# A change to a kernel

A Trainium2 kernel in raw Bass. Each change is traced through the code before it is run; then its result is given, and at the end why.

## The inputs

From the reference program:

~~~python
kernel_name = 'mk_gnn_resnorm_d2_gnn_r32_d3fb3a'
~~~

The reference program's inputs, by name, type and shape:

~~~text
x: float32 [3125, 128]
src: int32 [103125]
dst: int32 [103125]
edge_attr_64: float32 [103125, 64]
edge_weight: float32 [103125]
L1_gnn_W_node: float32 [128, 128]
L1_gnn_W_edge: float32 [128, 64]
L1_gnn_a: float32 [4, 96]
~~~

## The kernel

This version passes the check below. Parts that the changes do not touch are left out, as marked.

~~~python
from contextlib import ExitStack
import numpy as np
import concourse.bass as bass
from concourse import mybir
F32, BF16, I32 = mybir.dt.float32, mybir.dt.bfloat16, mybir.dt.int32
ALU, ACT = mybir.AluOpType, mybir.ActivationFunctionType
AX = mybir.AxisListType
P = 128
N, D, E, DE = 3125, 128, 103125, 64
H, HD = 4, 32
NB = -(-N // P)
NL = N - (NB - 1) * P
# ... lines 13 to 20 left out
BT = 2 * NB + 1
BTP = BT + 1
HT = BTP // 2
SLOTS = P * NB * BT
REC = 8
# ... lines 26 to 28 left out
assert NG * SG == NT and RR <= P and BT == 51 and HT == 26
# ... lines 30 to 32 left out
EPS = 1e-5
MW = D + H + 1
# ... lines 35 to 43 stand in the diff
    g_x = [nc.dram_tensor(f"g_x{l}", (TBL, D), F32, kind="Internal").ap() for l in range(LAYERS + 1)]
# ... lines 45 to 50 stand in the diff
            return c.enter_context(nc.sbuf_tensor(name, shape, dt))
        def sem(name):
            return ctx.enter_context(nc.semaphore(name))
        ident = sb("ident", [P, P], F32)
        identb = sb("identb", [P, P], BF16)
        ones = sb("ones", [P, P], F32)
        zerob = sb("zerob", [P, BANK], BF16)
        iota_nt = sb("iota_nt", [P, P, BTP], BF16)
        iota_n = sb("iota_n", [P, P], F32)
# ... lines 60 to 78 left out
        with ExitStack() as c:
# ... lines 80 to 95 left out
            eaT = sb("eaT", [P, 2, BANK], F32, c)
        with ExitStack() as c:
            r3 = sb("r3", [P, 2, HT, REC], F32, c)
            oh_d, oh_s = sb("oh_d", [P, 2, P, HT], BF16, c), sb("oh_s", [P, 2, P, HT], BF16, c)
            oh_w = sb("oh_w", [P, 2, 3, P, HT], BF16, c)
            loc = sb("loc", [P, 2, 2, HT], BF16, c)
# ... lines 102 to 107 stand in the diff
            curT = sb("curT", [P, NP], F32, c)
# ... lines 109 to 119 stand in the diff
            dlT = sb("dlT", [P, 2, P], F32, c)
# ... lines 121 to 123 left out
            zs = sb("zs", [P, 3, BTP, H], F32, c)
# ... lines 125 to 136 stand in the diff
            g_att = sb("g_att", [P, NT, H], F32, c)
# ... lines 138 to 145 left out
            g_s = sb("g_s", [P, 4, H], F32, c)
# ... lines 147 to 163 stand in the diff
        ANY_LAYERS = [("spmm", g_x[l], g_x[l + 1], 2) for l in range(LAYERS)]
# ... lines 165 to 168 left out
        def _(sp):
# ... lines 170 to 206 left out
            sp.dma_start(slots[SLOTS:SLOTS + P, :], zrec[:, 0:REC]).then_inc(s["zeroed"], 16)
            with sp.Fori(1, NG // 2) as g2:
                for buf in range(2):
                    sp.wait_ge(s["eaT_ps"], (g2 * 2 + (buf - 1)) * -(-SH // BPB))
                    load_attr(g2 * 2 + buf, buf)
            sp.wait_ge(s["eaT_ps"], (NG - 2) * -(-SH // BPB))
            load_attr(NG - 1, 0, last=1)
            all_slots = slots[0:SLOTS, :].rearrange("(p t) f -> p (t f)", p=P)
            def fast_layers():
                sp.wait_ge(s["need_ready"], 1)
                sp.wait_ge(s["edge_done"], 2)
                with sp.Fori(0, NB) as j:
                    sp.wait_ge(s["landed"], sp.value_load(need[0:1, bass.ds(j, 1)], min_val=1, max_val=2 * NG))
                    sp.sem_inc(s["block_in"], 1)
                    for c in range(2):
                        sp.wait_ge(s[f"r3_free{c}"], j + 1)
                        n = HT if c == 0 else HT - 1
                        sp.dma_start(r3[:, c, 0:n, :].rearrange("p t f -> p (t f)"),
                                     all_slots[:, bass.ds(j * (BT * REC) + c * HT * REC, n * REC)])\
                            .then_inc(s["r3a" if c == 0 else "r3b"], 16)
                sp.wait_ge(s["adj_out"], 16 * NB)
                with sp.Fori(0, LAYERS * NB // RING) as r:
                    for u in range(RING):
                        sp.wait_ge(s[f"a_used{u}"], r + 1)
                        sp.dma_start(ablk[:, u, :], adj[bass.ds((r % (NB // RING)) * RING + u, 1), :, :]
                                     .rearrange("o p n -> (o p) n")).then_inc(s[f"a{u}"], 16)
            def any_layers():
# ... lines 234 to 239 left out
                for t in g_x + [g_h, g_max, g_sum]:
                    w = t.shape[1]
                    sp.dma_start(t.rearrange("(p r) w -> p r w", p=P), g_zero[:, 0:w].rearrange("p (o w) -> p o w", o=1)
                                 .broadcast_to([P, TBL // P, w])).then_inc(s["g_zeroed"], 16)
# ... lines 244 to 250 left out
            def any_attention():
# ... lines 252 to 255 left out
                sp.dma_start(g_num, g_sum[0:NP, :].rearrange("(b p) d -> p b d", p=P)).then_inc(s["g_fin"], 16)
# ... lines 257 to 269 stand in the diff
                fast_layers()
            with sp.Else():
                any_layers()
            with sp.If(plain):
                fast_attention()
            with sp.Else():
                any_attention()
            sp.wait_ge(s["y_sb"], 1)
            sp.dma_start(out[0:(NB - 1) * P, :].rearrange("(b p) d -> p b d", p=P), cur[:, 0:NB - 1, :])\
                .then_inc(s["outs"], 16)
            sp.dma_start(out[(NB - 1) * P:N, :], cur[0:NL, NB - 1, :]).then_inc(s["outs"], 16)
            sp.wait_ge(s["outs"], 32)
        @block.gpsimd
        def _(pool):
# ... lines 284 to 290 left out
            pool.memset(identb[:, :], 0.0).then_inc(c, 1)
# ... lines 292 to 314 left out
            def scatter(g, k):
                pool.tensor_copy(st_rec[:, k, :, :], rec[:, bass.ds(g * SG + k * SH, SH), :]).then_inc(s["staged"], 1)
                pool.tensor_copy(st_slot[:, k, :], slot_i[:, bass.ds(g * SG + k * SH, SH)]).then_inc(s["staged"], 1)
                pool.wait_ge(s["staged"], g * 4 + (2 * k + 2))
                pool.sem_inc(s["armed"], 1)
# ... lines 320 to 323 left out
            def fast_scatter():
# ... lines 325 to 327 left out
                with pool.Fori(1, NG) as g:
                    pool.wait_ge(s["rec_se"], g + 2)
                    for k in range(2):
                        pool.wait_ge(s[f"half{k}"], g * (16 * SH))
                        pool.sem_inc(s["landed"], 1)
                        scatter(g, k)
                for k in range(2):
                    pool.wait_ge(s[f"half{k}"], NG * 16 * SH)
                    pool.sem_inc(s["landed"], 1)
            def any_tiles(k):
                kind, table, result, gathers = passes[k]
                n0 = k * NT
                with pool.Fori(0, NT) as t:
                    pool.wait_ge(s["g_keys"], t + (n0 + 1))
                    pool.sem_inc(s["g_armed"], 1)
# ... lines 343 to 353 left out
                    pool.sem_inc(s["g_armed"], 1)
# ... lines 355 to 357 left out
                    pool.sem_inc(s["g_done"], 1)
            def any_layers():
# ... lines 360 to 369 left out
                pool.sem_inc(s["g_done"], 1)
# ... lines 371 to 373 left out
            def any_attention():
# ... lines 375 to 380 stand in the diff
                fast_scatter()
# ... lines 382 to 388 stand in the diff
        def _(pe):
            for u in range(RING):
                pe.sem_inc(s[f"a_used{u}"], 1)
# ... lines 392 to 439 left out
            with pe.Fori(1, NG // 2) as g2:
                for buf in range(2):
                    group(g2 * 2 + buf, buf, (g2 + 1) * 32)
            group(NG - 1, 0, NG // 2 * 32 + 48)
# ... lines 444 to 471 stand in the diff
                    for g, bs in enumerate(groups):
                        pe.matmul(bank[g][:, 0:len(bs) * P], zerob[:, 0:P], zerob[:, 0:len(bs) * P], start=True, stop=False)
                    with pe.Fori(0, NB // RING) as r:
                        for u in range(RING):
                            pe.wait_ge(s[f"a{u}"], (l * (NB // RING) + r + 1) * 16)
                            pe.wait_ge(s["stage_sb"], l * NB + r * RING + (u + 1))
                            for g, bs in enumerate(groups):
                                w = len(bs) * P
                                m = pe.matmul(bank[g][:, 0:w], stage[:, u, :], ablk[:, u, g * BANK:g * BANK + w],
# ... lines 481 to 485 left out
                    for g, bs in enumerate(groups):
                        pe.wait_ge(s["lay_sb"], l * len(groups) + (g + 1))
# ... lines 488 to 490 left out
            def any_tiles(k):
                kind = passes[k][0]
# ... lines 493 to 515 left out
            groups = banks_of(NB)
# ... lines 517 to 522 left out
            for b in range(NB):
                g, k = divmod(b, 3)
                if k == 0:
                    pe.wait_ge(s["x1T_sb"], len(groups))
# ... lines 527 to 529 left out
                              start=True, stop=True)
# ... lines 531 to 627 stand in the diff
                any_attention()
        @block.scalar
# ... lines 630 to 635 stand in the diff
            act.mul(wedge[:, :], ones[:, 0:2 * H], 0.0)
            act.drain()
            act.copy(wedge[0:DE, 0:H], bank[2][0:DE, 0:H])
            act.copy(wedge[DE:2 * DE, H:2 * H], bank[2][DE:2 * DE, 0:H])
            act.drain()
            act.nop().then_inc(s["wt_sb"], 1)
            NC = -(-SH // BPB)
            def group(g):
                for ci in range(NC):
                    act.wait_ge(s["eaT_ps"], g * NC + (ci + 1))
                    w = (min(SH, BPB * (ci + 1)) - BPB * ci) * P
                    act.copy(eaT[:, ci % 2, 0:w], bank[5 + ci % 2][:, 0:w]).then_inc(s["eaT_sb"], 1)
                act.wait_ge(s["se_ps"], g + 1)
                act.copy(rec[:, bass.ds(g * SG, SG), H:2 * H].rearrange("p (k u) f -> p u k f", k=2),
                         bank[7][:, 0:SH * 2 * H].rearrange("p (u k f) -> p u k f", k=2, f=H)).then_inc(s["rec_se"], 1)
            with act.Fori(0, NG // 2) as g2:
                for b in range(2):
                    group(g2 * 2 + b)
            group(NG - 1)
# ... lines 655 to 671 stand in the diff
                        for u in range(RING):
                            act.wait_ge(s[f"a_used{u}"], l * (NB // RING) + r + 1)
                            act.copy(stage[:, u, :], cur[:, bass.ds(r * RING + u, 1), :].rearrange("p o n -> p (o n)"))\
                                .then_inc(s["stage_sb"], 1)
                    for g, bs in enumerate(groups):
                        act.wait_ge(s["lay_ps"], l * len(groups) + (g + 1))
                        act.copy(curT[:, g * BANK:g * BANK + len(bs) * P], bank[g][:, 0:len(bs) * P]).then_inc(s["lay_sb"], 1)
            def any_attention():
                with act.Fori(0, NT) as t:
                    act.wait_ge(s["g_arg"], t + 1)
                    act.activation(g_s[:, 2, :], g_s[:, 1, :], ACT.Exp).then_inc(s["g_ex"], 1)
                act.wait_ge(s["g_fin"], 32)
                act.activation(g_e[:, :, :], g_m[:, :, :], ACT.Exp, scale=-1.0).then_inc(s["g_emn"], 1)
# ... lines 685 to 688 left out
            groups = banks_of(NB)
            act.wait_ge(s["rs_var"], 1)
            act.activation(st[:, 2, :], st[:, 1, :], ACT.Sqrt).then_inc(s["rs_std"], 1)
            for g, bs in enumerate(groups):
                act.wait_ge(s["x1T_ps"], g + 1)
                act.copy(curT[:, g * BANK:g * BANK + len(bs) * P], bank[g][:, 0:len(bs) * P]).then_inc(s["x1T_sb"], 1)
            W = D + 2 * H
            for g in range(-(-NB // 3)):
                n = min(NB, 3 * g + 3) - 3 * g
# ... lines 698 to 720 stand in the diff
                any_attention()
            act.wait_ge(s["rs_var"], 2)
            act.activation(st[:, 2, :], st[:, 1, :], ACT.Sqrt).then_inc(s["rs_std"], 1)
        @block.vector
        def _(dve):
            def norm(dest, a, part):
# ... lines 727 to 736 left out
                dve.tensor_reduce(var, dest, AX.X, ALU.add)
                dve.drain()
                dve.tensor_scalar(var, var, 1.0 / D, EPS, ALU.mult, ALU.add)
                dve.drain()
                dve.nop().then_inc(s["rs_var"], 1)
                dve.wait_ge(s["rs_std"], part)
                dve.reciprocal(st[:, 3, :], std)
# ... lines 744 to 750 stand in the diff
            dve.tensor_single_scalar(ti[:, 0, :], dst_i[:, :], 7, op=ALU.arith_shift_right)
# ... lines 752 to 756 left out
            dve.tensor_scalar(diag[:, :], ident[:, :], dstb[:, 0:1], None, ALU.mult)
# ... lines 758 to 797 left out
            dve.sem_inc(s["bad_sb"], 1)
# ... lines 799 to 826 left out
            dve.sem_inc(s["bad_sb"], 1)
# ... lines 828 to 844 left out
            dve.sem_inc(s["flag_ready"], 1)
# ... lines 846 to 872 left out
            def fast_layers():
# ... lines 874 to 877 left out
                def one_hots(j, c):
                    dve.wait_ge(s["r3a" if c == 0 else "r3b"], j * 16 + 16)
# ... lines 880 to 888 left out
                    dve.drain()
# ... lines 890 to 896 stand in the diff
                    for k in range(3):
                        dve.tensor_tensor(oh_w[:, c, k, :, :], oh_s[:, c, :, :], tall(wsp[:, c, k, :]), ALU.mult)
                    dve.drain()
                    dve.nop().then_inc(s["oh_ready"], 1)
                def add_diagonal(j):
                    dve.wait_ge(s["row_sb"], (j + 1) * len(banks_of(NB)))
                    dve.wait_ge(s["diag_ps"], j + 1)
# ... lines 904 to 906 left out
                    dve.nop().then_inc(s["row_add"], 1)
# ... lines 908 to 914 left out
                groups = banks_of(NB)
# ... lines 916 to 929 left out
            def any_tiles(k):
                kind = passes[k][0]
# ... lines 932 to 935 left out
                with dve.Fori(0, NT) as t:
# ... lines 937 to 943 left out
                    dve.sem_inc(s["g_keys"], 1)
# ... lines 945 to 960 left out
                    elif kind == "max":
                        row = g_att[:, bass.ds(t, 1), :].rearrange("p o h -> p (o h)")
# ... lines 963 to 972 left out
                    else:
# ... lines 974 to 976 left out
                        dve.sem_inc(s["g_arg"], 1)
# ... lines 978 to 984 left out
                    dve.sem_inc(s["g_msgs"], 1)
# ... lines 986 to 997 left out
                    dve.sem_inc(s["g_news"], 1)
# ... lines 999 to 1011 left out
            def any_attention():
# ... lines 1013 to 1016 left out
                dve.sem_inc(s["g_hx"], 1)
# ... lines 1018 to 1039 left out
            groups = banks_of(NB)
# ... lines 1041 to 1043 left out
            for k in range(3):
                dve.tensor_copy(hsp[:, :, k, :], hx[:, :, :])
                dve.drain()
                if k < 2:
# ... lines 1048 to 1083 stand in the diff
                dve.wait_ge(s["emn_sb"], j + 1)
                dve.tensor_scalar(den[:, 0, :], num[:, D + H:D + H + 1].broadcast_to([P, H]), -1.0, float(E), ALU.mult, ALU.add)
                dve.drain()
                dve.tensor_tensor(den[:, 1, :], den[:, 0, :], emn[:, par, :], ALU.mult)
                dve.drain()
                dve.tensor_tensor(den[:, 2, :], den[:, 1, :], num[:, D:D + H], ALU.add)
                dve.drain()
                dve.reciprocal(den[:, 3, :], den[:, 2, :])
                dve.drain()
                dve.tensor_tensor(acc[:, bass.ds(j, 1), :].rearrange("p o (h d) -> p (o h) d", h=H),
# ... lines 1094 to 1119 stand in the diff
                dve.tensor_tensor(keep[0:RH, :, 1:P], dlT[0:RH, :, 1:P], dlT[0:RH, :, 0:P - 1], ALU.is_equal)
                dve.tensor_tensor(endz[0:RH, :, 0:P - 1], dlT[0:RH, :, 1:P], dlT[0:RH, :, 0:P - 1], ALU.not_equal)
                dve.drain()
                dve.tensor_tensor_scan(run[0:RH, :, :].rearrange("p k n -> p (k n)"),
                                       keep[0:RH, :, :].rearrange("p k n -> p (k n)"), bank[7][0:RH, 0:2 * P],
                                       0.0, ALU.mult, ALU.max)
                dve.drain()
# ... lines 1127 to 1134 stand in the diff
                for k in range(3):
                    dve.tensor_copy(zsp[:, k, :, :], zs[:, k, :, :])
                    dve.drain()
                    if k < 2:
# ... lines 1139 to 1148 stand in the diff
                dve.drain()
                dve.tensor_tensor(mm[:, 1, :], mm[:, 0, :], msp[:, 0, :], ALU.subtract)
                dve.drain()
                dve.tensor_copy(msp[:, 1, :], mm[:, 1, :])
                dve.drain()
                dve.tensor_tensor(mm[:, 2, :], mm[:, 1, :], msp[:, 1, :], ALU.subtract)
                dve.drain()
# ... lines 1156 to 1186 stand in the diff
                fast_attention()
            with dve.Else():
                any_attention()
            dve.tensor_tensor(acc[:, :, :], acc[:, :, :], cur[:, :, :], ALU.add)
            dve.drain()
            norm(cur[:, :, :], acc[:, :, :], 2)
            dve.nop().then_inc(s["y_sb"], 1)
# ... lines 1194 to 1207 left out
~~~

## The check

Each version is built for the chip and then run in the instruction-level simulator with its race detector on. The run must end, and the outputs must be finite and agree with the reference within bounds. A version can fail by a data race, a semaphore race, a deadlock, NaN or inf, wrong values, a read of memory that it has not written, or a refusal by the build. The simulator fills memory that was never written with NaN and refuses most reads of bytes that still belong to an earlier tile.

## Change 1, to the kernel above

~~~diff
--- before.py
+++ after.py
@@ -35,9 +35,16 @@
 BANK = 512
 BPB = BANK // P
 RING = 5
+NQ = BTP // BPB
+TI = -(-HT // BPB)
+HR, MR = 3, 4
 assert NB % RING == 0
 def banks_of(n):
     return [list(range(s, min(s + BPB, n))) for s in range(0, n, BPB)]
+def before(n, ring):
+    if n >= ring:
+        return NQ + n - ring + 1
+    return max(m for m in range(NQ) if m % ring == n) + 1
 def build(nc, x, src, dst, edge_attr, edge_weight, w_node, w_edge, att, out):
     ctx = ExitStack()
     slots = nc.dram_tensor("slots", (SLOTS + P, REC), F32, kind="Internal").ap()
@@ -45,6 +52,7 @@
     g_h = nc.dram_tensor("g_h", (TBL, GW), F32, kind="Internal").ap()
     g_max = nc.dram_tensor("g_max", (TBL, H), F32, kind="Internal").ap()
     g_sum = nc.dram_tensor("g_sum", (TBL, MW), F32, kind="Internal").ap()
+    turned = nc.dram_tensor("turned", (NB, P, BTP, 2, P), BF16, kind="Internal").ap()
     adj = nc.dram_tensor("adj", (NB, P, NP), F32, kind="Internal").ap()
     with ctx:
         def sb(name, shape, dt, c=ctx):
@@ -102,6 +110,7 @@
             wsp = sb("wsp", [P, 2, 3, HT], BF16, c)
             wres = sb("wres", [P, 2, 2, HT], F32, c)
             arow = sb("arow", [P, NP], F32, c)
+            tb = sb("tb", [P, 2, HT, 2, P], BF16, c)
         with ExitStack() as c:
             ablk = sb("ablk", [P, RING, NP], F32, c)
             stage = sb("stage", [P, RING, D], F32, c)
@@ -109,11 +118,11 @@
         early.close()
         with ExitStack() as c:
             hsp = sb("hsp", [P, NB, 3, D + 2 * H], BF16, c)
-            r6 = sb("r6", [P, BTP, REC], F32, c)
-            loc6 = sb("loc6", [P, 2, BTP], BF16, c)
-            s6, d16 = sb("s6", [P, P, BTP], BF16, c), sb("d16", [P, P, BTP], BF16, c)
-            d6 = sb("d6", [P, 2, BTP, P], F32, c)
-            dT, sT = sb("dT", [P, BTP, P], BF16, c), sb("sT", [P, 2, BTP, P], BF16, c)
+            r6 = sb("r6", [P, 3, BTP, REC], F32, c)
+            loc6 = sb("loc6", [P, 3, BTP], BF16, c)
+            d16 = sb("d16", [P, P, BTP], BF16, c)
+            d6 = sb("d6", [P, MR, BPB, P], F32, c)
+            rT = sb("rT", [P, 3, BTP, 2, P], BF16, c)
             dlr = sb("dlr", [P, BTP, H], F32, c)
             sc = sb("sc", [P, BTP, H], F32, c)
             sc2 = sb("sc2", [P, BTP, H], F32, c)
@@ -125,12 +134,12 @@
             zsp = sb("zsp", [P, 3, BTP, H], BF16, c)
             mm = sb("mm", [P, 3, H], F32, c)
             msp = sb("msp", [P, 3, H], BF16, c)
-            emn = sb("emn", [P, 2, H], F32, c)
+            emn = sb("emn", [P, 3, H], F32, c)
             den = sb("den", [P, 4, H], F32, c)
             num = sb("num", [P, MW], F32, c)
             me = sb("me", [P, BTP, H], F32, c)
-            ex = sb("ex", [P, 2, BTP, H], F32, c)
-            msg = sb("msg", [P, 2, BPB, MW], F32, c)
+            ex = sb("ex", [P, 3, BTP, H], F32, c)
+            msg = sb("msg", [P, MR, BPB, MW], F32, c)
         with ExitStack() as c:
             sb("any_skip", [P, NB * D + TP * (REC + 1) + 2 * SH * (REC + 1) + RING * (NP + D) + NP], F32, c)
             g_src, g_dst = sb("g_src", [P, NT], I32, c), sb("g_dst", [P, NT], I32, c)
@@ -147,17 +156,19 @@
             g_m, g_e = sb("g_m", [P, NB, H], F32, c), sb("g_e", [P, NB, H], F32, c)
         g_num = ablk[:, 0:2, :].rearrange("p r n -> p (r n)")[:, 0:NB * MW].rearrange("p (b n) -> p b n", b=NB)
         hx = ablk[:, 0:2, :].rearrange("p r n -> p (r n)")[:, 0:NB * (D + 2 * H)].rearrange("p (b n) -> p b n", b=NB)
+        HG, MG = (0, 1, 3), (7, 4)
+        CUTS, DCUTS = (3, 6, 9), (2, 4, 7)
         bank = [ctx.enter_context(nc.psum_tensor(f"bank{i}", [P, BANK], F32)) for i in range(8)]
         names = """consts clears ld_idx ld_w ld_x zeroed ea0 ea1 first_ready base_ready ahead_bc
             ahead_ready base_ps wt_ps wt_sb eaT_ps eaT_sb se_ps se_free rec_se place_ready place_ps place_sb
             place_free rec_ready staged armed half0 half1 landed need_ready block_in upto_sb upto_ps edge_done
-            r3a r3b r3_free0 r3_free1 oh_ready oh_used0 row_ps row_free row_sb diag_ps row_add adj_out
+            r3a r3b r3_free0 r3_free1 oh_ready oh_used0 oh_used1 row_ps row_free row_sb diag_ps row_add adj_out
             a0 a1 a2 a3 a4 a_used0 a_used1 a_used2 a_used3 a_used4 stage_sb stage_free lay_ps lay_sb lay_T cur_sb
             x1_ready x1T_ps x1T_sb h_ps h_sb h_split
-            r6_in r6_free d6_ready s6_ready d16_ready tr_ps tr_sb at_ps at_sb atT_ps z_sb zT_ps zs_sb v_ps m_sb emn_sb mg_ps arg_sb ex_sb
+            r6_in rT_in r6_free d6_ready d6_read loc_ready d16_ready turn_ps turn_sb turn_out0 turn_out1 at_ps at_sb atT_ps z_sb zT_ps zs_sb v_ps m_sb emn_sb mg_ps arg_sb ex_sb
             flag_ready bad_sb bad_ps key_bc2 g_init g_ld g_zeroed g_x0 g_keys g_bc g_in0 g_in1 g_in2 g_in3 g_in4 g_armed g_msgs g_arg g_ex g_tot g_news g_out
             g_done g_back g_backed g_hx g_hr g_fin g_emn
-            hg_ps msg_sb msg_used num_free y_sb scattered outs rs_var rs_std""".split()
+            hg_ps msg_sb msg_used num_free y_sb outs rs_var rs_std""".split()
         s = {n: sem(n) for n in names}
         e_rows = lambda t: t[0:RF * RW].rearrange("(r w) -> r w", w=RW)
         e_rest = lambda t: t[RF * RW:E].rearrange("(r w) -> r w", r=1)
@@ -257,13 +268,22 @@
                 sp.dma_start(g_m[:, :, :], g_max[0:NP, :].rearrange("(b p) d -> p b d", p=P)).then_inc(s["g_fin"], 16)
             def fast_attention():
                 sp.wait_ge(s["h_split"], 1)
-                def load_r6(j, n):
+                def load(j, n, b, turns=True):
                     sp.wait_ge(s["r6_free"], n + 1)
-                    sp.dma_start(r6[:, 0:BT, :].rearrange("p t f -> p (t f)"),
+                    sp.wait_ge(s["d6_read"], n + 1)
+                    sp.dma_start(r6[:, b, 0:BT, :].rearrange("p t f -> p (t f)"),
                                  all_slots[:, bass.ds(j * (BT * REC), BT * REC)]).then_inc(s["r6_in"], 16)
-                with sp.Fori(0, NB) as j:
-                    load_r6(j, j)
-                load_r6(NB - 1, NB)
+                    if turns:
+                        sp.wait_ge(s["hg_ps"], (n + 1) * NQ)
+                        for c in range(2):
+                            sp.dma_start(rT[:, b, c * HT:(c + 1) * HT, :, :].rearrange("p t k n -> p (t k n)"),
+                                         turned[bass.ds(j, 1), :, c * HT:(c + 1) * HT, :, :]
+                                         .rearrange("o p t k n -> (o p) (t k n)")).then_inc(s["rT_in"], 16)
+                with sp.Fori(0, NB // 3) as i:
+                    for b in range(3):
+                        load(i * 3 + b, i * 3 + b, b)
+                load(NB - 1, NB - 1, 0)
+                load(NB - 1, NB, 1, turns=False)
             sp.wait_ge(s["flag_ready"], 1)
             plain = sp.value_load(flag[0:1, 0:1], min_val=0, max_val=1)
             with sp.If(plain):
@@ -375,6 +395,22 @@
                 pool.wait_ge(s["g_hr"], 16)
                 for k in range(LAYERS, len(passes)):
                     any_tiles(k)
+            def fast_attention():
+                def d6_items(j, b):
+                    pool.wait_ge(s["loc_ready"], j + 1)
+                    for q in range(NQ):
+                        pool.wait_ge(s["msg_used"], j * NQ + before(q, MR))
+                        for v in range(BPB):
+                            pool.tensor_scalar(d6[:, q % MR, v, :], iota_n[:, :], r6[:, b, BPB * q + v, 2:3], None,
+                                               ALU.is_equal).then_inc(s["d6_ready"], 1)
+                    pool.drain()
+                    pool.sem_inc(s["d6_read"], 1)
+                for _ in range(3):
+                    pool.sem_inc(s["d6_read"], 1)
+                with pool.Fori(0, NB // 3) as i:
+                    for b in range(3):
+                        d6_items(i * 3 + b, b)
+                d6_items(NB - 1, 0)
             pool.wait_ge(s["flag_ready"], 1)
             plain = pool.value_load(flag[0:1, 0:1], min_val=0, max_val=1)
             with pool.If(plain):
@@ -382,7 +418,7 @@
             with pool.Else():
                 any_layers()
             with pool.If(plain):
-                pool.sem_inc(s["scattered"], 1)
+                fast_attention()
             with pool.Else():
                 any_attention()
         @block.tensor
@@ -444,28 +480,43 @@
             def fast_layers():
                 groups = banks_of(NB)
                 pe.wait_ge(s["rec_se"], NG + 1)
+                NG7 = len(groups)
+                RB = 4
+                def turn(j, c):
+                    for k in range(TI):
+                        n = c * TI + k
+                        pe.wait_ge(s["turn_sb"], j * (2 * TI) + (n + 1))
+                        for u in range(BPB * k, min(HT, BPB * (k + 1))):
+                            for v, rows in enumerate((oh_d, oh_s)):
+                                w = (u - BPB * k) * 2 + v
+                                m = pe.transpose(bank[5 + n % 2][:, :].bitcast(BF16)[:, w * P:(w + 1) * P],
+                                                 rows[:, c, :, u], identb[:, :])
+                        m.then_inc(s["turn_ps"], 1)
                 with pe.Fori(0, NB) as j:
                     for i in range(NB):
+                        g = i // BPB
                         if i % BPB == 0:
-                            pe.wait_ge(s["row_free"], j * len(groups) + (i // BPB + 1))
+                            last = max(n for n in range(NG7) if n % RB == g) if g < RB else NG7 + g - RB
+                            pe.wait_ge(s["row_free"], j * NG7 + (last + 1))
                         n = 0
                         for t in (2 * i, 2 * i + 1):
                             c, u = divmod(t, HT)
                             if u == 0:
                                 pe.wait_ge(s["oh_ready"], j * 2 + (c + 1))
                             for k in range(3):
-                                m = pe.matmul(bank[i // BPB][:, i % BPB * P:(i % BPB + 1) * P], oh_d[:, c, :, u],
+                                m = pe.matmul(bank[g % RB][:, i % BPB * P:(i % BPB + 1) * P], oh_d[:, c, :, u],
                                               oh_w[:, c, k, :, u], start=(n == 0), stop=(n == 5))
                                 n += 1
-                        if i == groups[i // BPB][-1]:
+                        if i == groups[g][-1]:
                             m.then_inc(s["row_ps"], 1)
                         elif 2 * i + 1 == HT - 1:
-                            m.then_inc(s["oh_used0"], 1)
+                            turn(j, 0)
                     pe.wait_ge(s["row_add"], j + 1)
                     for k in range(3):
                         m = pe.matmul(bank[7][:, 0:P], oh_d[:, 1, :, BT - 1 - HT], oh_w[:, 1, k, :, BT - 1 - HT],
                                       start=(k == 0), stop=(k == 2))
                     m.then_inc(s["diag_ps"], 1)
+                    turn(j, 1)
                 with pe.Fori(0, LAYERS) as l:
                     pe.wait_ge(s["row_sb"], NB * len(groups))
                     pe.wait_ge(s["cur_sb"], l * len(groups) + 1)
@@ -531,97 +582,79 @@
                 if k == 2 or b == NB - 1:
                     m.then_inc(s["h_ps"], 1)
             pe.wait_ge(s["h_split"], 1)
-            NQ = BTP // BPB
             def block_rows(j):
                 return hsp[:, bass.ds(j, 1), :, :].rearrange("p o k n -> p (o k) n")
             def src_rows(t, j):
                 return hsp[:, t // 2, :, :] if t < BT - 1 else block_rows(j)
-            def turn(j, par, lo, hi):
-                for q in range(lo, hi):
-                    if q == 0:
-                        pe.wait_ge(s["s6_ready"], j + 1)
-                        pe.wait_ge(s["d16_ready"], j + 1)
-                    if q >= 2:
-                        pe.wait_ge(s["tr_sb"], j * (2 * NQ) + 2 * (q - 1))
-                    for k, rows in enumerate((d16, s6)):
-                        for v in range(BPB):
-                            m = pe.transpose(bank[q % 2][:, k * BANK // 2:(k + 1) * BANK // 2].bitcast(BF16)[:, v * P:(v + 1) * P],
-                                             rows[:, :, BPB * q + v], identb[:, :])
-                    m.then_inc(s["tr_ps"], 1)
-            def gather_h(j, par, q):
-                if q >= 2:
-                    pe.wait_ge(s["msg_sb"], j * NQ + (q - 1))
+            def gather_h(j, b, q):
+                pe.wait_ge(s["msg_sb"], (j * NQ + before(q, HR)) * 2)
                 for v in range(BPB):
                     t = BPB * q + v
                     if t < BT:
                         for k in range(3):
-                            m = pe.matmul(bank[3 + q % 2][:, v * P:(v + 1) * P], sT[:, par, t, :], src_rows(t, j)[:, k, 0:D],
-                                          start=(k == 0), stop=(k == 2))
+                            m = pe.matmul(bank[HG[q % HR]][:, v * P:(v + 1) * P], rT[:, b, t, 1, :],
+                                          src_rows(t, j)[:, k, 0:D], start=(k == 0), stop=(k == 2))
                 m.then_inc(s["hg_ps"], 1)
-            def sum_dst(j, par, q):
+            def sum_dst(j, b, q):
                 if q == 0:
                     pe.wait_ge(s["num_free"], j + 1)
-                    pe.wait_ge(s["d6_ready"], j + 1)
-                pe.wait_ge(s["msg_sb"], j * NQ + (q + 1))
+                pe.wait_ge(s["d6_ready"], (j * NQ + (q + 1)) * BPB)
+                pe.wait_ge(s["msg_sb"], (j * NQ + (NQ + q + 1)) * 2)
                 for v in range(BPB):
                     t = BPB * q + v
                     if t < BT:
-                        m = pe.matmul(bank[2][:, 0:MW], d6[:, par, t, :], msg[:, q % 2, v, :],
+                        m = pe.matmul(bank[2][:, 0:MW], d6[:, q % MR, v, :], msg[:, q % MR, v, :],
                                       start=(t == 0), stop=(t == BT - 1))
                 m.then_inc(s["msg_used"], 1)
-            def step(j, par, sums=True):
-                def sums_of(lo, hi):
-                    for q in range(lo, hi):
-                        if sums:
-                            if q < NQ:
-                                gather_h(j - 1, 1 - par, q)
-                            if q >= 1:
-                                sum_dst(j - 1, 1 - par, q - 1)
-                for part in range(6):
-                    turn(j, par, 2 * part, 2 * part + 2 if part < 5 else NQ)
-                    sums_of(part, part + 1)
+            def sums_of(j, b, lo, hi):
+                for q in range(lo, hi):
+                    if q < NQ:
+                        gather_h(j, b, q)
+                    if q >= HR - 1:
+                        sum_dst(j, b, q - (HR - 1))
+            def step(j, b, sums=True):
+                def sums_to(lo, hi):
+                    if sums:
+                        sums_of(j - 1, (b - 1) % 3, lo, hi)
+                pe.wait_ge(s["rT_in"], j * 32 + 32)
                 for t in range(BT):
-                    if t % BPB == 0:
-                        pe.wait_ge(s["tr_sb"], j * (2 * NQ) + (2 * (t // BPB) + 2))
                     o = bank[5 + t // 40][:, t % 40 * 3 * H:(t % 40 + 1) * 3 * H]
-                    pe.matmul(o, sT[:, par, t, :], src_rows(t, j)[:, :, D:D + H], start=True, stop=False)
-                    m = pe.matmul(o, dT[:, t, :], block_rows(j)[:, :, D + H:D + 2 * H], start=False, stop=True)
+                    pe.matmul(o, rT[:, b, t, 1, :], src_rows(t, j)[:, :, D:D + H], start=True, stop=False)
+                    m = pe.matmul(o, rT[:, b, t, 0, :], block_rows(j)[:, :, D + H:D + 2 * H], start=False, stop=True)
                 m.then_inc(s["at_ps"], 1)
-                sums_of(6, 7)
+                sums_to(0, CUTS[0])
                 pe.wait_ge(s["at_sb"], j + 1)
                 for k in range(2):
                     for n, a in enumerate((sc, dlr)):
                         m = pe.transpose(bank[7][0:HT * H, (2 * n + k) * P:(2 * n + k + 1) * P],
                                          a[:, k * HT:(k + 1) * HT, :].rearrange("p t h -> p (t h)"), ident[:, :])
                 m.then_inc(s["atT_ps"], 1)
-                sums_of(7, 9)
+                sums_to(CUTS[0], CUTS[1])
                 pe.wait_ge(s["z_sb"], j + 1)
                 for k in range(2):
                     m = pe.transpose(bank[7][:, k * HT * H:(k + 1) * HT * H], run[0:HT * H, k, :], ident[0:HT * H, 0:HT * H])
                 m.then_inc(s["zT_ps"], 1)
-                sums_of(9, 10)
+                sums_to(CUTS[1], CUTS[2])
                 pe.wait_ge(s["zs_sb"], j + 1)
+                pe.wait_ge(s["d16_ready"], j + 1)
                 for t in range(BT):
                     m = pe.matmul(bank[5 + t // 40][:, t % 40 * 3 * H:(t % 40 + 1) * 3 * H], d16[:, :, t],
                                   zsp[:, :, t, :], start=True, stop=True)
                 m.then_inc(s["v_ps"], 1)
-                sums_of(10, 12)
+                sums_to(CUTS[2], NQ + HR - 1)
                 pe.wait_ge(s["m_sb"], j + 1)
                 for t in range(BT):
-                    m = pe.matmul(bank[6 + t // 40][:, t % 40 * 3 * H:(t % 40 + 1) * 3 * H], dT[:, t, :],
+                    m = pe.matmul(bank[MG[t // 40]][:, t % 40 * 3 * H:(t % 40 + 1) * 3 * H], rT[:, b, t, 0, :],
                                   msp[:, :, :].rearrange("p k h -> p (k h)"), start=True, stop=True)
                 m.then_inc(s["mg_ps"], 1)
-                sums_of(12, NQ + 1)
             def fast_attention():
+                pe.sem_inc(s["hg_ps"], 3 * NQ)
+                pe.sem_inc(s["msg_used"], NQ)
                 step(0, 0, sums=False)
-                with pe.Fori(0, (NB - 1) // 2) as i:
-                    step(i * 2 + 1, 1)
-                    step(i * 2 + 2, 0)
-                for q in range(NQ + 1):
-                    if q < NQ:
-                        gather_h(NB - 1, 0, q)
-                    if q >= 1:
-                        sum_dst(NB - 1, 0, q - 1)
+                with pe.Fori(0, NB // 3) as i:
+                    for u in range(3):
+                        step(i * 3 + (u + 1), (u + 1) % 3)
+                sums_of(NB - 1, 0, 0, NQ + HR - 1)
             with pe.If(plain):
                 fast_attention()
             with pe.Else():
@@ -630,6 +663,7 @@
         def _(act):
             act.sem_inc(s["rec_se"], 1)
             act.sem_inc(s["row_free"], len(banks_of(NB)))
+            act.sem_inc(s["turn_sb"], 2)
             act.wait_ge(s["wt_ps"], 1)
             act.copy(wext[:, 0:D], bank[0][:, 0:D])
             act.copy(wext[:, D:D + 2 * H], bank[1][:, 0:2 * H])
@@ -655,17 +689,38 @@
             act.nop().then_inc(s["edge_done"], 1)
             def fast_layers():
                 groups = banks_of(NB)
-                with act.Fori(0, NB) as j:
+                NG7 = len(groups)
+                def turn(j, c, first):
+                    if not first:
+                        act.wait_ge(s[f"turn_out{c}"], j * 16)
+                    for k in range(TI):
+                        act.wait_ge(s["turn_ps"], j * (2 * TI) + (c * TI + k + 1))
+                        n = min(HT, BPB * (k + 1)) - BPB * k
+                        act.copy(tb[:, c, BPB * k:BPB * k + n, :, :].rearrange("p t k n -> p (t k n)"),
+                                 bank[5 + (c * TI + k) % 2][:, :].bitcast(BF16)[:, 0:n * 2 * P]).then_inc(s["turn_sb"], 1)
+                    act.drain()
+                    act.sem_inc(s[f"oh_used{c}"], 1)
+                    act.wait_ge(s["turn_sb"], j * (2 * TI) + ((c + 1) * TI + 2))
+                    act.dma_start(turned[bass.ds(j, 1), :, c * HT:(c + 1) * HT, :, :].rearrange("o p t k n -> (o p) (t k n)"),
+                                  tb[:, c, :, :, :].rearrange("p t k n -> p (t k n)")).then_inc(s[f"turn_out{c}"], 16)
+                def row(j, first=False):
+                    if not first:
+                        act.wait_ge(s["adj_out"], j * 16)
                     for g, bs in enumerate(groups):
-                        act.wait_ge(s["row_ps"], j * len(groups) + (g + 1))
-                        act.copy(arow[:, g * BANK:g * BANK + len(bs) * P], bank[g][:, 0:len(bs) * P])
+                        if g == HT // 2 // BPB:
+                            turn(j, 0, first)
+                        act.wait_ge(s["row_ps"], j * NG7 + (g + 1))
+                        act.copy(arow[:, g * BANK:g * BANK + len(bs) * P], bank[g % 4][:, 0:len(bs) * P])
                         act.drain()
                         act.nop().then_inc(s["row_free"], 1)
                         act.nop().then_inc(s["row_sb"], 1)
                     act.wait_ge(s["row_add"], j + 2)
                     act.dma_start(adj[bass.ds(j, 1), :, :].rearrange("o p n -> (o p) n"), arow[:, :])\
                         .then_inc(s["adj_out"], 16)
-                    act.wait_ge(s["adj_out"], j * 16 + 16)
+                    turn(j, 1, first)
+                row(0, first=True)
+                with act.Fori(1, NB) as j:
+                    row(j)
                 with act.Fori(0, LAYERS) as l:
                     act.wait_ge(s["cur_sb"], l * len(groups) + 1)
                     with act.Fori(0, NB // RING) as r:
@@ -698,23 +753,16 @@
                 act.wait_ge(s["h_ps"], g + 1)
                 act.copy(hx[:, 3 * g:3 * g + n, :].rearrange("p b n -> p (b n)"), bank[g % 8][:, 0:n * W]).then_inc(s["h_sb"], 1)
             act.wait_ge(s["h_split"], 1)
-            NQ = BTP // BPB
-            def step(j, par):
-                for q in range(NQ):
-                    act.wait_ge(s["tr_ps"], j * NQ + (q + 1))
-                    for k, rows in enumerate((dT[:, BPB * q:BPB * (q + 1), :], sT[:, par, BPB * q:BPB * (q + 1), :])):
-                        act.copy(rows.rearrange("p t n -> p (t n)"),
-                                 bank[q % 2][:, k * BANK // 2:(k + 1) * BANK // 2].bitcast(BF16)).then_inc(s["tr_sb"], 1)
-                act.copy(d6[:, par, :, :], d16[:, :, :].rearrange("p n t -> p t n")).then_inc(s["d6_ready"], 1)
+            def step(j, b):
                 act.wait_ge(s["m_sb"], j + 1)
-                act.activation(emn[:, par, :], mm[:, 0, :], ACT.Exp, scale=-1.0).then_inc(s["emn_sb"], 1)
+                act.activation(emn[:, b, :], mm[:, 0, :], ACT.Exp, scale=-1.0).then_inc(s["emn_sb"], 1)
                 act.wait_ge(s["arg_sb"], j + 1)
-                act.activation(ex[:, par, 0:BT, 0:H], me[:, 0:BT, :], ACT.Exp).then_inc(s["ex_sb"], 1)
+                act.activation(ex[:, b, 0:BT, 0:H], me[:, 0:BT, :], ACT.Exp).then_inc(s["ex_sb"], 1)
             def fast_attention():
                 step(0, 0)
-                with act.Fori(0, (NB - 1) // 2) as i:
-                    step(i * 2 + 1, 1)
-                    step(i * 2 + 2, 0)
+                with act.Fori(0, NB // 3) as i:
+                    for u in range(3):
+                        step(i * 3 + (u + 1), (u + 1) % 3)
             with act.If(plain):
                 fast_attention()
             with act.Else():
@@ -744,7 +792,7 @@
                 dve.drain()
                 dve.tensor_tensor(dest, a, wide(st[:, 3, :]), ALU.mult)
                 dve.drain()
-            for n in ("r3_free0", "r3_free1", "r6_free", "row_add", "num_free"):
+            for n in ("r3_free0", "r3_free1", "row_add", "num_free"):
                 dve.sem_inc(s[n], 1)
             dve.wait_ge(s["ld_idx"], 64)
             dve.wait_ge(s["consts"], 16)
@@ -890,7 +938,7 @@
                     dve.tensor_tensor(wres[:, c, 1, :], wres[:, c, 0, :], wsp[:, c, 1, :], ALU.subtract)
                     dve.drain()
                     dve.tensor_copy(wsp[:, c, 2, :], wres[:, c, 1, :])
-                    dve.wait_ge(s["oh_used0" if c == 0 else "diag_ps"], j)
+                    dve.wait_ge(s[f"oh_used{c}"], j)
                     dve.tensor_tensor(oh_s[:, c, :, :], iota_h, tall(loc[:, c, 0, :]), ALU.is_equal)
                     dve.tensor_tensor(oh_d[:, c, :, :], iota_h, tall(loc[:, c, 1, :]), ALU.is_equal)
                     dve.drain()
@@ -1048,36 +1096,33 @@
                     dve.tensor_tensor(hx[:, :, :], hx[:, :, :], hsp[:, :, k, :], ALU.subtract)
                     dve.drain()
             dve.nop().then_inc(s["h_split"], 1)
-            NQ = BTP // BPB
             RH = HT * H
-            def take_records(j):
+            def take_records(j, b):
                 dve.wait_ge(s["r6_in"], j * 16 + 16)
-                dve.tensor_copy(loc6[:, 0, :], r6[:, :, 1])
-                dve.tensor_copy(loc6[:, 1, :], r6[:, :, 2])
-                dve.tensor_copy(dlr[:, :, :], r6[:, :, 2:3].broadcast_to([P, BTP, H]))
-                dve.drain()
-            def one_hot(rows, local, ready):
-                dve.tensor_tensor(rows[:, :, :], iota_nt[:, :, :],
-                                  local.rearrange("p (o t) -> p o t", o=1).broadcast_to([P, P, BTP]), ALU.is_equal)\
-                    .then_inc(s[ready], 1)
+                dve.tensor_copy(loc6[:, b, :], r6[:, b, :, 2])
+                dve.tensor_copy(dlr[:, :, :], r6[:, b, :, 2:3].broadcast_to([P, BTP, H]))
+                dve.drain()
+                dve.sem_inc(s["loc_ready"], 1)
+            def one_hot(b):
+                dve.tensor_tensor(d16[:, :, :], iota_nt[:, :, :],
+                                  loc6[:, b, :].rearrange("p (o t) -> p o t", o=1).broadcast_to([P, P, BTP]),
+                                  ALU.is_equal).then_inc(s["d16_ready"], 1)
             def messages(j, par, lo, hi):
                 for q in range(lo, hi):
                     n = min(BT, BPB * (q + 1)) - BPB * q
                     if q == 0:
                         dve.wait_ge(s["ex_sb"], j + 1)
-                    dve.wait_ge(s["hg_ps"], j * NQ + (q + 1))
-                    if q >= 2:
-                        dve.wait_ge(s["msg_used"], j * NQ + (q - 1))
-                    dve.tensor_copy(msg[:, q % 2, 0:n, D:D + H], ex[:, par, BPB * q:BPB * q + n, :])
+                    dve.wait_ge(s["hg_ps"], j * NQ + (3 * NQ + q + 1))
+                    dve.wait_ge(s["msg_used"], j * NQ + before(q, MR))
+                    dve.tensor_copy(msg[:, q % MR, 0:n, D:D + H], ex[:, par, BPB * q:BPB * q + n, :])\
+                        .then_inc(s["msg_sb"], 1)
                     dve.tensor_tensor(
-                        msg[:, q % 2, 0:n, 0:D].rearrange("p t (h d) -> p t h d", h=H),
-                        bank[3 + q % 2][:, 0:n * P].rearrange("p (t h d) -> p t h d", h=H, d=HD),
+                        msg[:, q % MR, 0:n, 0:D].rearrange("p t (h d) -> p t h d", h=H),
+                        bank[HG[q % HR]][:, 0:n * P].rearrange("p (t h d) -> p t h d", h=H, d=HD),
                         ex[:, par, BPB * q:BPB * q + n, 0:H].rearrange("p t (h o) -> p t h o", o=1).broadcast_to([P, n, H, HD]),
-                        ALU.mult)
-                    dve.drain()
-                    dve.sem_inc(s["msg_sb"], 1)
+                        ALU.mult).then_inc(s["msg_sb"], 1)
             def finish(j, par):
-                dve.wait_ge(s["msg_used"], (j + 1) * NQ)
+                dve.wait_ge(s["msg_used"], (j + 2) * NQ)
                 dve.tensor_copy(num[:, :], bank[2][:, 0:MW])
                 dve.drain()
                 dve.sem_inc(s["num_free"], 1)
@@ -1094,26 +1139,25 @@
                                   num[:, 0:D].rearrange("p (h d) -> p h d", h=H),
                                   den[:, 3, :].rearrange("p (h o) -> p h o", o=1).broadcast_to([P, H, HD]), ALU.mult)
                 dve.drain()
-            def sum_parts(b):
-                for lo, hi, k in ((0, 40, b), (40, BT, b + 1)):
+            def sum_parts(b0, b1):
+                for lo, hi, k in ((0, 40, b0), (40, BT, b1)):
                     dve.tensor_reduce(sc2[:, lo:hi, :], bank[k][:, 0:(hi - lo) * 3 * H]
                                       .rearrange("p (t k h) -> p t h k", k=3, h=H), AX.X, ALU.add)
                 dve.drain()
-            def step(j, par, sums=True):
+            def step(j, b, sums=True):
                 def msgs(lo, hi):
                     if sums:
-                        messages(j - 1, 1 - par, lo, hi)
-                msgs(0, 6)
+                        messages(j - 1, (b - 1) % 3, lo, hi)
                 dve.wait_ge(s["at_ps"], j + 1)
-                sum_parts(5)
-                dve.tensor_tensor(sc2[:, 0:BT, :], sc2[:, 0:BT, :], r6[:, 0:BT, H:2 * H], ALU.add)
+                sum_parts(5, 6)
+                dve.tensor_tensor(sc2[:, 0:BT, :], sc2[:, 0:BT, :], r6[:, b, 0:BT, H:2 * H], ALU.add)
                 dve.drain()
                 dve.sem_inc(s["r6_free"], 1)
                 dve.scalar_tensor_tensor(out=sc[:, 0:BT, :], in0=sc2[:, 0:BT, :], scalar=0.2, in1=sc2[:, 0:BT, :],
                                          op0=ALU.mult, op1=ALU.max)
                 dve.drain()
                 dve.sem_inc(s["at_sb"], 1)
-                msgs(6, 7)
+                msgs(0, DCUTS[0])
                 dve.wait_ge(s["atT_ps"], j + 1)
                 dve.tensor_copy(dlT[0:RH, :, :].rearrange("p k n -> p (k n)"), bank[7][0:RH, 2 * P:4 * P])
                 dve.drain()
@@ -1127,8 +1171,8 @@
                 dve.tensor_tensor(run[0:RH, :, :], run[0:RH, :, :], endz[0:RH, :, :], ALU.mult)
                 dve.drain()
                 dve.sem_inc(s["z_sb"], 1)
-                take_records(j + 1)
-                msgs(7, 9)
+                take_records(j + 1, (b + 1) % 3)
+                msgs(DCUTS[0], DCUTS[1])
                 dve.wait_ge(s["zT_ps"], j + 1)
                 dve.tensor_copy(zs[:, 0, :, :].rearrange("p t h -> p (t h)"), bank[7][:, 0:BTP * H])
                 dve.drain()
@@ -1139,10 +1183,9 @@
                         dve.tensor_tensor(zs[:, k + 1, :, :], zs[:, k, :, :], zsp[:, k, :, :], ALU.subtract)
                         dve.drain()
                 dve.sem_inc(s["zs_sb"], 1)
-                one_hot(s6, loc6[:, 0, :], "s6_ready")
-                msgs(9, 10)
+                msgs(DCUTS[1], DCUTS[2])
                 dve.wait_ge(s["v_ps"], j + 1)
-                sum_parts(5)
+                sum_parts(5, 6)
                 dve.tensor_reduce(mm[:, 0, :], sc2[:, 0:BT, :].rearrange("p t h -> p h t"), AX.X, ALU.max)
                 dve.drain()
                 dve.tensor_copy(msp[:, 0, :], mm[:, 0, :])
@@ -1156,31 +1199,30 @@
                 dve.tensor_copy(msp[:, 2, :], mm[:, 2, :])
                 dve.drain()
                 dve.sem_inc(s["m_sb"], 1)
-                msgs(10, 12)
-                dve.wait_ge(s["d6_ready"], j + 1)
-                one_hot(d16, loc6[:, 1, :], "d16_ready")
+                one_hot((b + 1) % 3)
+                msgs(DCUTS[2], NQ)
                 dve.wait_ge(s["mg_ps"], j + 1)
-                sum_parts(6)
+                sum_parts(*MG)
                 dve.tensor_tensor(me[:, 0:BT, :], sc[:, 0:BT, :], sc2[:, 0:BT, :], ALU.subtract)
                 dve.drain()
                 dve.sem_inc(s["arg_sb"], 1)
-                msgs(12, NQ)
                 if sums:
-                    finish(j - 1, 1 - par)
+                    finish(j - 1, (b - 1) % 3)
             def fast_attention():
-                dve.memset(r6[:, BT:BTP, :], 0.0)
+                dve.memset(r6[:, :, BT:BTP, :], 0.0)
                 dve.memset(sc[:, BT:BTP, :], 0.0)
                 dve.memset(keep[:, :, 0:1], 0.0)
                 dve.memset(endz[:, :, P - 1:P], 1.0)
                 dve.memset(msg[:, :, :, D + H:MW], 1.0)
                 dve.drain()
-                take_records(0)
-                one_hot(s6, loc6[:, 0, :], "s6_ready")
-                one_hot(d16, loc6[:, 1, :], "d16_ready")
+                dve.sem_inc(s["r6_free"], 3)
+                dve.sem_inc(s["msg_sb"], 2 * NQ)
+                take_records(0, 0)
+                one_hot(0)
                 step(0, 0, sums=False)
-                with dve.Fori(0, (NB - 1) // 2) as i:
-                    step(i * 2 + 1, 1)
-                    step(i * 2 + 2, 0)
+                with dve.Fori(0, NB // 3) as i:
+                    for u in range(3):
+                        step(i * 3 + (u + 1), (u + 1) % 3)
                 messages(NB - 1, 0, 0, NQ)
                 finish(NB - 1, 0)
             with dve.If(plain):
~~~

### Trace

1. Hunks in order.
 - Constants: `NQ`=13, `TI`=7, `HR`=3, `MR`=4, helper `before`.
 - New DRAM `turned`, new SBUF `tb`; `r6`, `loc6`, `rT`, `emn`, `ex` in three slots; `d6`, `msg` in four. `s6`, `dT`, `sT` go.
 - Banks `HG` (0,1,3), `MG` (7,4); new semaphores `rT_in`, `d6_read`, `loc_ready`, `turn_*`, `oh_used1`.
 - SP: `load` fills `r6` and `rT`. Pool: `d6_items` builds `d6`.
 - PE: row banks become `g % 4`, `turn` uses banks 5 and 6; the attention steps are rescheduled.
 - ACT: `turn` copies to `tb` and sends it to `turned`; `row` waits later for `adj_out`.
 - DVE: `oh_used{c}`, three-slot records, `msg_sb` twice per group.

2. `before`. MR=4 gives 13, 10, 11, 12 for q=0..3, then 13+q-3. HR=3 gives 13, 11, 12, then 13+q-2. With `pe.sem_inc(s["msg_used"], NQ)`, block j, q=1 waits 13j+10, which is the sum of q=9 in block j-1, the last user of slot 1. For j=0, q=4 it is 14, the sum of q=0. On the doubled `msg_sb`, preset to 26, gather q=3 of block 0 waits 28, which is message 0 complete. The counts hold at the first, middle and last trips.

3. Can PE and DVE block each other? PE does gathers 0..2 and sum 0, then the transposes; DVE after `at_sb` does messages 0 and 1. PE then does gathers 3..5 and sums 1..3, and DVE does messages 2 and 3 after `z_sb`. `sums_to(6,9)` needs messages up to 6, which `msgs(4,7)` supplies after `zs_sb`. The rest needs messages 7..12, supplied by `msgs(DCUTS[2], NQ)` after `m_sb`. PE reaches each supplying gather before it needs the message, so no cycle appears.

4. Pool `tensor_scalar` takes F32 SBUF operands and a [P,1] pointer from `r6`; no PSUM is touched. Column 51 of `r6` is memset before `loc_ready`. `d6_ready` climbs 52 per block and PE waits (13j+q+1)*4. This is legal and ordered.

5. Row banks. `row_free` starts at 7. For g=0 the wait is 7j+5, the copy of group 4 of block j-1 from bank 0; for g=4 it is 7j+8, the copy of group 0 in the same block. Turn n uses bank 5+n%2, preset 2, wait 14j+n+1: n=2 needs copy 0. A 1024-wide bf16 piece is exactly 2 KiB, and the transposes fill aligned pairs. `oh_used{c}` rises after the last transpose of that half, and PE completes matmuls in order, so the one-hot reuse is safe.

6. `MG` banks: bank 7 was last read by DVE into `zs`, before `zs_sb` and so before `m_sb`; bank 4 has no other user in a step. The next `atT` writes bank 7 after `at_sb`, which follows `sum_parts(*MG)` in DVE order. No collision there.

7. Who orders the `turned` writes before the `turned` reads? ACT issues `act.dma_start(turned[...], tb...)` with `.then_inc(s[f"turn_out{c}"], 16)`. The only wait is `act.wait_ge(s[f"turn_out{c}"], j * 16)`, met at j=1..24, so the largest value waited for is 24*16=384. That proves blocks 0..23. The DMA of block 24 brings 400, and no line waits for 400. `turn_out0` and `turn_out1` are new names, so unchanged lines left out cannot hold such a wait.

8. Could another wait cover it? SP's `load` waits on `r6_free`, `d6_read`, `hg_ps`, and earlier on `h_split` and `adj_out` 16*NB. `adj_out` belongs to another DMA, and the `turned` DMA for c=1 is issued after it. `h_split` comes from DVE and says nothing of that completion. The Trainium skill's DMA page says that a DMA reading what an earlier one wrote must wait on the first one's completion semaphore, and that nothing orders DMAs across engines. So `load(NB - 1, NB - 1, 0)` reads `turned[24]` with no order against ACT's write: a DRAM race on every schedule.

9. Does the same gap touch SBUF sooner? Before `tb` in its scope come `r3` 1664, `oh_d` and `oh_s` 26624, `oh_w` 39936, `loc` 208, `wsp` 312, `wres` 416 and `arow` 12800 bytes: 81960. The scope closes and later buffers reuse those bytes. The attention scope begins after `early.close()`, lower by the early part that `any_skip` names: NB*D*4=12800 plus 36*TP plus 72*SH, about 44 KB with some 806 tiles. There `hsp` 20400, `r6` 4992, `loc6` 312, `d16` 13312, `d6` 8192 put `rT` at 47208..127080, and `sc` near 127912. `tb` lies at about 126000..152600. So the `msg` memset probably writes bytes that the block-24 DMA still reads, unordered. TP, SH and the base are left out, so this is likely, not certain; it would be met before any record is taken.

10. `r6_in`. Presets `r6_free` 3, `d6_read` 3, `hg_ps` 39 let SP issue loads 0, 1 and 2 with no wait on completion. DVE waits 16, yet 48 increments may be in flight; `rT_in` at 32 has 96. The Trainium skill's DMA page warns that two DMAs in flight sharing one semaphore can meet a wait early. This is a second fault, a semaphore race, met at `take_records(0, 0)`.

11. Slot reuse in `rT`: load 3 waits `hg_ps` 52, the end of block 0's gathers, after its `at` and `mg` matmuls in PE order. Load 25 to slot 1 waits 26 on `r6_free` and `d6_read`, block 22 done. Both are sound.

12. Weighing: the missing completion wait on the last `turned` transfer is certain, as a DRAM race against SP's read and probably earlier as an SBUF race of `tb` against the `msg` memset. The shared `r6_in` and `rT_in` counts are the nearest rival, met after the memsets but before the read of block 24. The forecast is a failure by a data race, with the semaphore race as second choice.

Verdict before the run: it fails with a data race (chance of passing: 7 in 100).

### Result

The version failed with a data race.

~~~text
PsumBankConflict: PSUM bank conflict (core 0): PE WRITE(bank5) and the earlier Activation READ(bank5) both use PSUM bank 5, partitions 0-31, and nothing orders them: the earlier instruction is Activation instruction #720 and engine PE is only synchronized with Activation instructions through #719.
Prior Instruction I-5174 : ACT TensorCopy wait:S[turn_ps]>=R[Activation_tmp_5171] out=[dt.bfloat16@tb_set+11776:[[13312, 128], [1, 1024]]] in=[dt.bfloat16@bank5_set:[[1024, 128], [1, 1024]]]  update:S[turn_sb]++1
Current Instruction I-2258 :  PE Matmult out=[dt.float32@bank5_set:[[512, 128], [1, 512]]] in=[dt.bfloat16@zerob_set:[[512, 128], [1, 512]], dt.bfloat16@zerob_set:[[512, 128], [1, 128]]] start_tensor_calc=True stop_tensor_calc=False tile_size=(128, 128) tile_position=(0, 0) 
~~~

## Trying a fix

Bank 5 holds three things. `tb_set+11776` is c=1, k=5 (6656+5120), so `I-5174` is the copy of piece n=12 in ACT's `turn`. `I-2258` is the `zerob` matmul opening layer group 5. PE waits only for `row_sb`, raised before `turn(j, 1)`; moving the transposes to banks 5 and 6 set this off. Two presets plus 14 copies per block make 352 the needed `turn_sb` count; it covers bank 6 too.

The same tail is open elsewhere: `adj_out` now precedes `turn(24, 1)`, so SP may load `ablk` over `oh_d`, which PE still transposes, and step 7's last `turned` transfer is unawaited. SP needs both `turn_out` counts at 400 before `ablk`. Step 10's overlapping loads need each issue ordered after the previous completion, which keeps three slots.

~~~diff
--- before.py
+++ after.py
@@ -237,4 +237,6 @@
                             .then_inc(s["r3a" if c == 0 else "r3b"], 16)
                 sp.wait_ge(s["adj_out"], 16 * NB)
+                for c in range(2):
+                    sp.wait_ge(s[f"turn_out{c}"], 16 * NB)
                 with sp.Fori(0, LAYERS * NB // RING) as r:
                     for u in range(RING):
@@ -272,8 +274,10 @@
                     sp.wait_ge(s["r6_free"], n + 1)
                     sp.wait_ge(s["d6_read"], n + 1)
+                    sp.wait_ge(s["r6_in"], n * 16)
                     sp.dma_start(r6[:, b, 0:BT, :].rearrange("p t f -> p (t f)"),
                                  all_slots[:, bass.ds(j * (BT * REC), BT * REC)]).then_inc(s["r6_in"], 16)
                     if turns:
                         sp.wait_ge(s["hg_ps"], (n + 1) * NQ)
+                        sp.wait_ge(s["rT_in"], n * 32)
                         for c in range(2):
                             sp.dma_start(rT[:, b, c * HT:(c + 1) * HT, :, :].rearrange("p t k n -> p (t k n)"),
@@ -518,4 +522,5 @@
                     m.then_inc(s["diag_ps"], 1)
                     turn(j, 1)
+                pe.wait_ge(s["turn_sb"], NB * 2 * TI + 2)
                 with pe.Fori(0, LAYERS) as l:
                     pe.wait_ge(s["row_sb"], NB * len(groups))
~~~

At 352 every ACT read of banks 5 and 6 is complete before PE opens the layer groups. The 400 waits put the last transposes and transfers before `ablk`, and through `h_split` before the attention buffers. Load n waits for 16n and 32n, exactly what earlier loads supply, so no wait lacks its increments. No space is added. The remaining risk is an attention fault not yet reached, such as an unseen line using a changed bank or layout. Chance of passing: 72 in 100.

The patched version passed the check.

The run confirms that the patch clears the bank fault; it was not run on a chip. No run tested the `turn_out`, `r6_in` or `rT_in` waits alone. The last two give up having several loads of one kind in flight; one semaphore per slot would also have done, so step 10 did not "need" them. Beside "PE waits only for `row_sb`" stands `cur_sb`, and bank 5 "holds three things" undercounts: `eaT`, `x1T` and attention use it too.

## Why change 1 failed

The deciding rule is the Trainium skill's: PSUM is guarded by bank and quadrant, and the hardware does not arbitrate.

Before the change ACT copied all seven row banks before its last `row_sb` increment, so PE's wait for that count also covered bank 5.

On a chip an overlap in time raises `PSUM_COLLISION`, and the colliding read mostly gets wrong data; a zeroing matmul that ran wholly before the copy would leave it zeros to read. Whether timing brings either about was not run.

The trace in hindsight. The forecast of a data race was right but rested on another cause: steps 7 and 8 decided it through `turned`, while the run stopped at bank 5. Step 5 had the needed numbers, "preset 2, wait 14j+n+1", but never went on to the layers' zeroing matmuls.

Step 9 guessed addresses from left-out sizes; the result does not settle it. The gap of steps 7 and 8 is likely real, since waits reach 384 of 400; in the patched version SP waits for both `turn_out` counts at 16 * NB. Step 10's shared counts are likely a further fault: the later increments are ordered neither after the wait nor after the increments that it counted. The patched version issues each load after the one before it of the same kind has completed.

To carry over. When a change gives a PSUM bank a new ring user, subtract the preset from the writer's last wait to see which reads stay unproved, then check the next phase's first write to each of those banks against them.
